# A change to a kernel

A Trainium2 kernel in raw Bass. Each change is traced through the code before it is run; then its result is given, and at the end why.

## The inputs

From the reference program:

~~~python
kernel_name = 'mk_prb_d1_jaxref_r4_09bffb'
_drawn_inputs = setup_inputs
def setup_inputs(seed: int=0):
    np.random.seed(seed)
    _w = jnp.asarray
    def _L0_attn_setup():
        import jax, jax.numpy as jnp
        import numpy as np
        import math
        N_EMBD = 512
        N_HEADS = 16
        HEAD_DIM = N_EMBD // N_HEADS
        CTX = 512
        def alibi_bias(seq_len: int, n_heads: int) -> jnp.ndarray:
            i = jnp.arange(seq_len)[:, None]
            j = jnp.arange(seq_len)[None, :]
            pos = jnp.where(j <= i, (j - i).astype(jnp.float32), 0.0)
            slopes = 2.0 ** (-8.0 / jnp.arange(1, n_heads + 1, dtype=jnp.float32))
            return slopes[:, None, None] * pos[None, :, :]
        def causal_mask(seq_len: int) -> jnp.ndarray:
            i = jnp.arange(seq_len)[:, None]
            j = jnp.arange(seq_len)[None, :]
            return jnp.where(j > i, -jnp.inf, 0.0).astype(jnp.float32)
        key = jax.random.key(seed)
        k_x, k_qkv, k_o = jax.random.split(key, 3)
        scale = 1.0 / math.sqrt(N_EMBD)
        x = jax.random.normal(k_x, (2, CTX, N_EMBD), dtype=jnp.float32)
        W_qkv = jax.random.normal(k_qkv, (N_EMBD, 3 * N_EMBD), dtype=jnp.float32) * scale
        W_o = jax.random.normal(k_o, (N_EMBD, N_EMBD), dtype=jnp.float32) * scale
        return {'x': x, 'W_qkv': W_qkv, 'W_o': W_o}
    _L0_attn_in = _L0_attn_setup()
    def _L0_ffn_setup():
        import jax, jax.numpy as jnp
        import numpy as np
        B, S, H, E = (4, 512, 512, 8)
        key = jax.random.key(seed)
        k_x, k_wg, k_w, k_b = jax.random.split(key, 4)
        x = jax.random.normal(k_x, (B, S, H), dtype=jnp.float32)
        wg = jax.random.normal(k_wg, (H, E), dtype=jnp.float32) * (1.0 / np.sqrt(H))
        W = jax.random.normal(k_w, (E, H, H), dtype=jnp.float32) * (1.0 / np.sqrt(H))
        b = jax.random.normal(k_b, (E, H), dtype=jnp.float32) * 0.01
        return {'x': x, 'wg': wg, 'W': W, 'b': b}
    _L0_ffn_in = _L0_ffn_setup()
    _d = {'L0_attn_x': _L0_attn_in['x'], 'L0_attn_W_qkv': _L0_attn_in['W_qkv'], 'L0_attn_W_o': _L0_attn_in['W_o'], 'L0_ffn_wg': _L0_ffn_in['wg'], 'L0_ffn_W': _L0_ffn_in['W'], 'L0_ffn_b': _L0_ffn_in['b']}
    _x0 = _d['L0_attn_x']
    _d['L0_attn_x'] = jax.random.normal(jax.random.fold_in(jax.random.key(seed), 1), (2, 2048, 512), dtype=_x0.dtype)
    del _x0
    return _d
def setup_inputs(seed=0):
    import zlib
    import numpy as np
    out = dict(_drawn_inputs(seed))
    spreads = {}
    factors = {'L0_ffn_b': 8.0}
    for name, (base, spread) in spreads.items():
        noise = np.random.default_rng([zlib.crc32(name.encode()), seed]).standard_normal(out[name].shape)
        drawn = base * np.exp(spread * noise) if base else spread * noise
        out[name] = jnp.asarray(drawn.astype(out[name].dtype))
    for name, factor in factors.items():
        out[name] = (out[name] * factor).astype(out[name].dtype)
    return out
~~~

## The kernel

This version passes the check below. Parts that the changes do not touch are left out, as marked.

~~~python
from contextlib import ExitStack
import numpy as np
import concourse.bass as bass
from concourse import mybir
from concourse.alu_op_type import AluOpType as ALU
F32 = mybir.dt.float32
F32R = mybir.dt.float32r
BF16 = mybir.dt.bfloat16
I32 = mybir.dt.int32
ACT = mybir.ActivationFunctionType
AX = mybir.AxisListType
P = 128
B, S, D = 2, 2048, 512
H, DH = 16, 32
E = 8
N = B * S
CH = 512
NCH = N // CH
TPC = CH // P
NT = N // P
KC = D // P
HG = P // DH
G = B * H // HG
GB = H // HG
QT = S // P
QC = S // CH
SLOT_TILES = NT + E - 1
SLOTS = (SLOT_TILES + 1) * P
Y_BUFS = 2
EPS = 1e-5
NEG = -1e30
SCALE = float(np.float32(1.0) / np.sqrt(np.float32(DH)))
SLOPES = [float(np.float32(2.0) ** (np.float32(-8.0) / np.float32(i))) for i in range(1, H + 1)]
ROW_ALIBI = 3 * DH
ROW_MAX = ROW_ALIBI + 2
ROWS = ROW_MAX + 2
ROUNDS = [(c, jb) for c in range(QC) for jb in range(TPC * (c + 1))]
NR = len(ROUNDS)
MAX_UNITS = [(i, kc, hh) for i in range(QT) for kc in range(i // TPC + 1) for hh in range(HG)]
NMU = len(MAX_UNITS)
NSU = NR * HG
S_BANKS, M_BANKS, P_SLOTS = 3, 3, 4
PAIR_OF = {}
for _r, (_c, _jb) in enumerate(ROUNDS):
    if _jb < TPC * _c:
        PAIR_OF[_r] = len(PAIR_OF) // 2
NPAIR = len(PAIR_OF) // 2
PAIR_LAST = {p: r for r, p in PAIR_OF.items()}
LAST_ROUND = [max(r for r, (cc, _) in enumerate(ROUNDS) if cc == c) for c in range(QC)]
UNIT, FOLD, TURN, SPLIT = "unit", "fold", "turn", "split"
OF_CHUNK = [[u for u, (i, _, _) in enumerate(MAX_UNITS) if i // TPC == c] for c in range(QC)]
def spread(events, rounds):
    n = len(rounds)
    return {r: events[len(events) * k // n:len(events) * (k + 1) // n] for k, r in enumerate(rounds)}
def units_of(dg, *chunks):
    return [(dg, UNIT, u) for c in chunks for u in OF_CHUNK[c]]
def plan(parts, chains):
    out = [[] for _ in range(NR)]
    for part in parts:
        for r, events in part.items():
            out[r] += events
    for dg, c, r in chains:
        out[r] = [(dg, FOLD, c), *out[r], (dg, TURN, c)]
        out[r + 1] = [(dg, SPLIT, c), *out[r + 1]]
    return out
AHEAD = 14
RATE = NMU // NR
STREAM = units_of(1, *range(QC))
EARLY = STREAM[:RATE * (NR - AHEAD)]
LATE = [(0, UNIT, u) for _, _, u in STREAM[RATE * (NR - AHEAD):]]
PLAN_MID = plan([spread(LATE, range(0, AHEAD)), spread(EARLY, range(AHEAD, NR))],
                [(0, 3, AHEAD), (1, 0, AHEAD + 4), (1, 1, AHEAD + 12), (1, 2, AHEAD + 24)])
PLAN_LAST = plan([spread(LATE, range(0, AHEAD))], [(0, 3, AHEAD)])
PLAN_BEFORE = [units_of(0, 0) + [(0, FOLD, 0)] + units_of(0, 1)[:8] + [(0, TURN, 0), (0, SPLIT, 0)] + units_of(0, 1)[8:]]
PLAN_FIRST = plan([spread(units_of(0, 2), range(0, 9)), spread(units_of(0, 3), range(9, 21)),
                   spread(units_of(1, 0, 1, 2), range(21, NR - 2)), spread(EARLY[OF_CHUNK[3][0]:], range(NR - 2, NR))],
                  [(0, 1, 0), (0, 2, 9), (0, 3, 21), (1, 0, 24), (1, 1, 30), (1, 2, NR - 2)])
def max_banks(this, before, ahead):
# ... lines 79 to 81 left out
    for k, e in enumerate(mine):
        bank = (len(mine) - 1 - k) % M_BANKS
        last = None
        if k >= M_BANKS:
            last = mine[k - M_BANKS]
        elif theirs:
            dg, kind, n = theirs[len(theirs) - 1 - bank]
            last = (dg - ahead, kind, n)
        out[e] = bank, last
    return out
BANKS_BEFORE = max_banks(PLAN_BEFORE, [], 0)
BANKS_FIRST = max_banks(PLAN_FIRST, PLAN_BEFORE, 0)
BANKS_MID = max_banks(PLAN_MID, PLAN_MID, 1)
BANKS_LAST = max_banks(PLAN_LAST, PLAN_MID, 1)
def plan_of(g, last):
    if last:
        return PLAN_LAST, BANKS_LAST
    if isinstance(g, int) and g == 0:
        return PLAN_FIRST, BANKS_FIRST
    return PLAN_MID, BANKS_MID
LEAVE_AT = {(LAST_ROUND[c] + 1) % NR: ((LAST_ROUND[c] + 1) // NR, c) for c in range(QC)}
QUARTERS = 4
INVERT_AT = {(LAST_ROUND[c] + 2 + k) % NR: ((LAST_ROUND[c] + 2 + k) // NR, c, k)
             for c in range(QC) for k in range(QUARTERS)}
Y_BEFORE_PAIR = {min([p for p in range(NPAIR) if PAIR_LAST[p] > (LAST_ROUND[c] + 2 + QUARTERS) % NR] or [NPAIR]):
# ... lines 107 to 109 left out
def wait_past(eng, sem, count):
    if not isinstance(count, int) or count > 0:
        eng.wait_ge(sem, count)
def earlier_user(u, ring, per_group):
    if u >= ring:
        return 0, u - ring
    return 1, max(v for v in range(per_group) if v % ring == u % ring)
def prenorm_alibi_attention_plus_top1_experts(nc, x, w_qkv, w_o, w_g, w_e, b_e, out):
# ... lines 118 to 120 left out
    m.q_hi_d = nc.dram_tensor("q_hi_d", [G, P, S], F32).ap()
    m.q_lo_d = nc.dram_tensor("q_lo_d", [G, P, S], F32).ap()
    m.k_hi_d = nc.dram_tensor("k_hi_d", [G, P, S], F32).ap()
    m.k_lo_d = nc.dram_tensor("k_lo_d", [G, P, S], F32).ap()
    m.v_d = nc.dram_tensor("v_d", [N, D], F32).ap()
    m.xn_d = nc.dram_tensor("xn_d", [N, D], F32).ap()
    m.y_d = nc.dram_tensor("y_d", [G, P, S], F32).ap()
    m.slot_x_d = nc.dram_tensor("slot_x_d", [SLOTS, D], F32).ap()
    m.slot_y_d = nc.dram_tensor("slot_y_d", [SLOT_TILES * P, D], F32).ap()
    m.k_rows_d = nc.dram_tensor("k_rows_d", [4, H, S], F32).ap()
    m.q_rows_d = nc.dram_tensor("q_rows_d", [6, HG, S], F32).ap()
    with ExitStack() as held:
        def sb(name, shape, dt):
            return held.enter_context(nc.sbuf_tensor(name, shape, dt))
# ... lines 135 to 145 left out
        with ExitStack() as c:
            with nc.sbuf_tensor("w_nat", [P, 2, E, KC, D], F32) as m.w_nat:
                pass
            m.q_aug = c.enter_context(nc.sbuf_tensor("q_aug", [P, 2, HG, S], F32R))
            m.k_aug = c.enter_context(nc.sbuf_tensor("k_aug", [P, 2, HG, S], F32R))
            attend(nc, m)
            right = lambda n, s, d: held.enter_context(nc.sbuf_tensor(n, s, d, side="right"))
# ... lines 153 to 157 left out
def project_and_route(nc, m):
    NQK = 2 * D // P
    NG = NQK + TPC
    BANKS = 4
    AHEAD = 6
    NV = 12
    EIGHTS = P // H
    KEYS = S // EIGHTS
    ZEROED = 2
    with ExitStack() as c:
        sb = lambda n, s, d: c.enter_context(nc.sbuf_tensor(n, s, d))
        pb = lambda n, s, d: c.enter_context(nc.psum_tensor(n, s, d))
        sem = lambda n: c.enter_context(nc.semaphore(n))
# ... lines 171 to 261 left out
        def chunk_pairs(eng, body):
            body(0, 0, True)
            body(0, 1, True)
            with eng.Fori(1, NCH // 2 - 1) as i:
                body(i, 0, True)
                body(i, 1, True)
            body(NCH // 2 - 1, 0, True)
            body(NCH // 2 - 1, 1, False)
        with nc.Block() as block:
# ... lines 271 to 307 left out
            def _(pool):
# ... lines 309 to 319 left out
                for h in range(H):
                    here = slice(h * EIGHTS, (h + 1) * EIGHTS)
                    nc.gpsimd.memset(cols_row[0:1, 0, here], SLOPES[h]).then_inc(cols_set, 1)
                    nc.gpsimd.memset(cols_row[0:1, 1, here], float(h * S)).then_inc(cols_set, 1)
                pool.wait_ge(cols_set, 2 * H)
                pool.dma_start(slope_col[:, 0:1], cols_row[0:1, 0, :]).then_inc(cols_loaded, 16)
# ... lines 326 to 416 left out
                def low_parts(ch, half):
                    for k in range(KC):
                        dve.wait_ge(tr_hi_done, ch * KC + k + 1)
                        nc.vector.tensor_tensor(xT_lo[:, half, k], trans_ps[:, k % 2], xT_hi[:, half, k].bitcast(F32),
                                                ALU.subtract).then_inc(tr_lo_done, 1)
                steps = [0]
                def step(ins):
                    steps[0] += 1
                    ins.then_inc(step_done, 1)
                    dve.wait_ge(step_done, steps[0])
                def by_tile(a):
                    return a.unsqueeze(2).to_broadcast([P, NT, E])
                v = nc.vector
                def shift_logits():
                    dve.wait_ge(made, 6)
                    step(v.tensor_copy(rank_f[:], rank_i[:]))
                    step(v.tensor_copy(full_f[:], full_i[:]))
                    dve.wait_ge(logits_ready, 1)
                    step(v.tensor_copy(lg2[:], log_ps[:, :, E:2 * E]))
                    step(v.tensor_tensor(lg[:], log_ps[:, :, 0:E], lg2[:], ALU.add))
                    step(v.tensor_reduce(col[:], lg[:], AX.X, ALU.max))
                    v.tensor_tensor(lg[:], lg[:], by_tile(col[:]), ALU.subtract).then_inc(shifted, 1)
                def gates():
                    dve.wait_ge(exp_done, 1)
                    step(v.tensor_reduce(col[:], ex[:], AX.X, ALU.add))
                    step(v.reciprocal(rcp[:], col[:]))
                    step(v.tensor_tensor(probs[:], ex[:], by_tile(rcp[:]), ALU.mult))
                    step(v.tensor_reduce(m.gate[:], probs[:], AX.X, ALU.max))
                def first_of_largest():
                    step(v.tensor_tensor(cand[:], probs[:], by_tile(m.gate[:]), ALU.is_equal))
                    step(v.tensor_tensor(cand[:], cand[:], rank_f[:].unsqueeze(1).to_broadcast([P, NT, E]), ALU.mult))
                    step(v.tensor_reduce(col[:], cand[:], AX.X, ALU.max))
                    step(v.tensor_tensor(hot[:], cand[:], by_tile(col[:]), ALU.is_equal))
                    v.tensor_copy(hot_bf[:], hot[:]).then_inc(hot_ready, 1)
# ... lines 451 to 483 left out
                def route_before(e):
                    if e == 2:
                        shift_logits()
                    elif e == 4:
                        gates()
                    elif e == 5:
                        first_of_largest()
# ... lines 491 to 520 left out
                def root_of(ch):
                    act.wait_ge(var_done, ch * NV + 7)
                    nc.scalar.activation(root[:], var_eps[:], ACT.Sqrt).then_inc(root_done, 1)
                def high_parts(ch, half):
                    for k in range(KC):
                        act.wait_ge(transposed, ch * KC + k + 1)
                        nc.scalar.activation(xT_hi[:, half, k], trans_ps[:, k % 2], ACT.Copy).then_inc(tr_hi_done, 1)
# ... lines 528 to 555 left out
            def _(pe):
                def transposes(ch, half):
                    pe.wait_ge(xn_done, (ch + 1) * TPC)
                    for k in range(KC):
                        wait_past(pe, tr_lo_done, ch * KC + k - 1)
                        for a in range(TPC):
                            last = nc.tensor.transpose(trans_ps[:, k % 2, a * P:(a + 1) * P],
                                                       xn[:, half, a, k * P:(k + 1) * P], m.ident[:])
                        last.then_inc(transposed, 1)
                def body(i, half, more):
# ... lines 566 to 573 left out
                    for n in range(NG):
                        if n == AHEAD and more:
                            transposes(ch + 1, 1 - half)
                        if n == 1 and not more:
                            pe.wait_ge(router_copied, NCH)
                            for t in range(NT):
                                turned = nc.tensor.transpose(log_ps[:, t], logT[:, t * P:(t + 1) * P], m.ident[0:2 * E, 0:2 * E])
                            turned.then_inc(logits_ready, 1)
                        if n == NQK and not more:
                            pe.wait_ge(hot_ready, 1)
                            nc.tensor.matmul(rank_ps, tri[:], hot_bf[:], start=True, stop=True)
                            nc.tensor.matmul(total_ps, ones_bf[:], hot_bf[:], start=True, stop=True).then_inc(counted, 1)
                        if n == 0:
                            wait_past(pe, copied, ch * NG)
                        elif n >= BANKS:
                            pe.wait_ge(lo_done, ch * NQK + n - BANKS + 1)
                        for k in range(KC):
                            for p, (x_part, w_part) in enumerate(((xT_hi, w_hi), (xT_lo, w_hi), (xT_hi, w_lo))):
                                if n < NQK:
                                    lhs, rhs = w_part[:, k, n * P:(n + 1) * P], x_part[:, half, k]
                                else:
                                    a = n - NQK
                                    lhs, rhs = x_part[:, half, k, a * P:(a + 1) * P], w_part[:, k, 2 * D:3 * D]
                                last = nc.tensor.matmul(group_ps[:, n % BANKS], lhs, rhs,
                                                        start=(k == 0 and p == 0), stop=(k == KC - 1 and p == 2))
                        last.then_inc(group_done, 1)
                pe.wait_ge(ident_done, 1)
# ... lines 601 to 604 left out
def attend(nc, m):
    with ExitStack() as c:
        sb = lambda n, s, d: c.enter_context(nc.sbuf_tensor(n, s, d))
        pb = lambda n, s, d: c.enter_context(nc.psum_tensor(n, s, d))
        sem = lambda n: c.enter_context(nc.semaphore(n))
        q_aug, k_aug = m.q_aug, m.k_aug
        v_sb = sb("v_sb", [P, 2, QT, P], F32)
        probs = sb("probs_sb", [P, P_SLOTS, HG, CH], F32)
# ... lines 613 to 620 left out
        y_sb, den_sb = acc_sb[:, :, 0], acc_sb[:, :, 1]
        score_ps = pb("score_ps", [P, S_BANKS, CH], F32)
        max_ps = pb("max_ps", [P, M_BANKS, CH], F32)
        acc_ps = pb("acc_ps", [P, 2, CH], F32)
        y_ps, den_ps = acc_ps[:, 0], acc_ps[:, 1]
        aug_loaded = [sem("aug_loaded0"), sem("aug_loaded1")]
        first_loaded = [sem(f"first_loaded{cc}") for cc in range(QC - 1)]
        v_loaded = [sem("v_loaded0"), sem("v_loaded1")]
        max_rows_loaded = [sem("max_rows_loaded0"), sem("max_rows_loaded1")]
        y_stored = [sem("y_stored0"), sem("y_stored1")]
        max_scored, max_taken = sem("max_scored"), sem("max_taken")
        max_blank, folded, neg_done, max_turned, max_hi_done, max_lo_done = (
            sem("max_blank"), sem("folded"), sem("neg_done"), sem("max_turned"), sem("max_hi_done"), sem("max_lo_done"))
        bias_ready, scored, exp_done, pv_done, pair_added, pair_used = (
            sem("bias_ready"), sem("scored"), sem("probs_ready"), sem("pv_done"), sem("pair_added"), sem("pair_used"))
        experts_loaded = sem("experts_loaded")
        accs_left, inverted, y_done = sem("accs_left"), sem("inverted"), sem("y_done")
        xn_loaded, slots_stored = [sem("xn_loaded0"), sem("xn_loaded1")], sem("slots_stored")
        XN_TILES = 4
        AUG = 16 * 8
        MAX_ROWS = 16 * (1 + 2 * HG)
        def groups(eng, step):
            step(0, 0, True, False)
            step(1, 1, False, False)
            with eng.Fori(1, G // 2 - 1) as i:
                step(2 * i, 0, False, False)
                step(2 * i + 1, 1, False, False)
            step(G - 2, 0, False, False)
            step(G - 1, 1, False, True)
        def base(eng, g, per_group):
            if isinstance(g, int):
                return g * per_group
            r = eng.alloc_register(f"base{nc.next_id()}")
            eng.reg_mov(r, g * per_group)
            return eng.snap(r, min_val=2 * per_group, max_val=G * per_group)
        with nc.Block() as block:
            @block.sync
            def _(sp):
                def load_qk(g, half, here, loaded):
                    gb = g % GB
                    for part, (kk, qq) in enumerate(((m.k_hi_d, m.q_hi_d), (m.k_lo_d, m.q_hi_d), (m.k_hi_d, m.q_lo_d))):
                        rows = slice(part * DH, (part + 1) * DH)
                        for aug, d in ((k_aug, kk), (q_aug, qq)):
                            sp.dma_start(aug[rows, half, :, here].bitcast(F32),
                                         d[g].rearrange("(h d) n -> d h n", d=DH)[:, :, here]).then_inc(loaded, 16)
                    sp.dma_start(k_aug[ROW_ALIBI:ROWS, half, :, here].bitcast(F32),
                                 m.k_rows_d.rearrange("r (g h) n -> g r h n", h=HG)[gb][:, :, here]).then_inc(loaded, 16)
                    sp.dma_start(q_aug[ROW_ALIBI:ROWS, half, :, here].bitcast(F32), m.q_rows_d[0:4, :, here]).then_inc(loaded, 16)
                def load(g, half):
                    wait_past(sp, pv_done, (g - 1) * NR)
                    if isinstance(g, int) and g == 1:
                        sp.wait_ge(slots_stored, 16 * NT)
                    if isinstance(g, int) and g == 0:
                        for cc in range(QC - 1):
                            load_qk(g, half, slice(cc * CH, (cc + 1) * CH), first_loaded[cc])
                    else:
                        load_qk(g, half, slice(0, S), aug_loaded[half])
                    gb = g % GB
                    v_bg = m.v_d.rearrange("(b j p) (g e) -> b g p j e", b=B, p=P, e=P)
                    sp.dma_start(v_sb[:, half], v_bg[g // GB, gb]).then_inc(v_loaded[half], 16)
                    if isinstance(g, int) and g == 0:
                        load_qk(g, half, slice(S - CH, S), aug_loaded[half])
                def max_rows(g, cc, half):
                    n, here = g * QC + cc, slice(cc * CH, (cc + 1) * CH)
                    sp.wait_ge(max_lo_done, n + 1)
                    sp.dma_start(q_aug[ROW_ALIBI:ROW_MAX, half, :, here].bitcast(F32), m.q_rows_d[4:6, :, here]).then_inc(
                        max_rows_loaded[cc % 2], 16)
                    for row, part in ((ROW_MAX, max_hi), (ROW_MAX + 1, max_lo)):
                        for hh in range(HG):
                            sp.dma_start(q_aug[row:row + 1, half, hh, here].bitcast(F32),
                                         part[hh * TPC:(hh + 1) * TPC, cc % 2].bitcast(F32)).then_inc(max_rows_loaded[cc % 2], 16)
                def y_out(g, cc):
                    sp.wait_ge(y_done, g * QC + cc + 1)
                    sp.dma_start(m.y_d[g, :, cc * CH:(cc + 1) * CH], y_sb[:, cc % 2]).then_inc(y_stored[cc % 2], 16)
                def step(g, half, first, last):
                    if first:
                        max_rows(g, 1, half)
                    elif not last:
                        load(g + 1, 1 - half)
                    else:
                        sp.wait_ge(pv_done, g * NR)
                        for e in range(E):
                            sp.dma_start(m.w_nat[:, 1 - e // (E // 2), e % (E // 2)], m.w_e[e].rearrange("(k p) n -> p k n", p=P)).then_inc(
                                experts_loaded, 16)
                    if first:
                        y_out(g, 0)
                        max_rows(g, 2, half)
                        load(g + 1, 1 - half)
                        y_out(g, 1)
                        max_rows(g, 3, half)
                        max_rows(g + 1, 0, 1 - half)
                        max_rows(g + 1, 1, 1 - half)
                        y_out(g, 2)
                        max_rows(g + 1, 2, 1 - half)
                        return
                    y_out(g - 1, QC - 1)
                    y_out(g, 0)
                    max_rows(g, 3, half)
                    if not last:
                        max_rows(g + 1, 0, 1 - half)
                    y_out(g, 1)
                    if not last:
                        max_rows(g + 1, 1, 1 - half)
                    y_out(g, 2)
                    if last:
                        y_out(g, 3)
                    else:
                        max_rows(g + 1, 2, 1 - half)
# ... lines 729 to 735 left out
            def _(pool):
                def bias_of(g, half):
                    wait_past(pool, exp_done, (g - 1) * NSU)
                    nc.gpsimd.tensor_copy(bias[:, half], m.alibi_bias[:, bass.ts(g % GB, HG * QT)]).then_inc(bias_ready, 1)
# ... lines 740 to 742 left out
                def load_rows(k):
                    t0 = k * XN_TILES
                    pool.dma_start(rows_sb[t0 // (NT // 2)][:, t0 % (NT // 2):t0 % (NT // 2) + XN_TILES],
                                   xn_t[:, t0:t0 + XN_TILES]).then_inc(xn_loaded[k % 2], 16)
                pool.wait_ge(aug_loaded[0], AUG)
                pool.wait_ge(max_rows_loaded[0], MAX_ROWS)
                load_rows(0)
                def to_slots(k):
                    if k + 1 < NT // XN_TILES:
                        load_rows(k + 1)
                    pool.wait_ge(xn_loaded[k % 2], 16 * (k // 2 + 1))
                    for t in range(k * XN_TILES, (k + 1) * XN_TILES):
                        pool.indirect_dma_start(
                            m.slot_x_d, bass.IndirectOffsetOnAxis(ap=m.slot[:, t:t + 1], axis=0),
                            rows_sb[t // (NT // 2)][:, t % (NT // 2)], None).then_inc(slots_stored, 16)
                pieces = {0: range(0, 3), 1: range(3, 4), 2: range(4, NT // XN_TILES)}
                def normalise(g, cc):
                    n = g * QC + cc
                    pool.wait_ge(inverted, (n + 1) * QUARTERS)
                    nc.gpsimd.tensor_tensor(y_sb[:, cc % 2], y_sb[:, cc % 2], den_sb[:, cc % 2], ALU.mult).then_inc(y_done, 1)
                def step(g, half, first, last):
                    if not last:
                        bias_of(g + 1, 1 - half)
                    exps, used = base(pool, g, NSU), base(pool, g, NPAIR)
                    for p in range(NPAIR + 1):
                        if p in Y_BEFORE_PAIR:
                            back, cc = Y_BEFORE_PAIR[p]
                            if not (first and back):
                                normalise(g - back, cc)
                        if p == NPAIR:
                            break
                        if first:
                            for k in pieces.get(p, []):
                                to_slots(k)
                        r1 = PAIR_LAST[p]
                        s0, s1 = (r1 - 1) % P_SLOTS, r1 % P_SLOTS
                        if not (first and p < 2):
                            pool.wait_ge(pair_used, used + (p - 1))
                        for hh in range(HG):
                            pool.wait_ge(exp_done, exps + (r1 * HG + hh + 1))
                            nc.gpsimd.tensor_tensor(pair_sum[:, p % 2, hh], probs[:, s0, hh], probs[:, s1, hh],
                                                    ALU.add).then_inc(pair_added, 1)
# ... lines 785 to 787 left out
            def _(dve):
                nc.vector.memset(neg_max[:], 0.0).then_inc(max_blank, 1)
                dve.wait_ge(max_blank, 1)
                part = part_max[:].rearrange("p (h i) k -> p h i k", h=HG)
                def take_max(u, bank, units):
                    i, kc, hh = MAX_UNITS[u]
                    w = min(CH, (i + 1) * P - kc * CH)
                    dve.wait_ge(max_scored, units + (u + 1))
                    nc.vector.tensor_reduce(part_max[:, hh * QT + i, kc:kc + 1], max_ps[:, bank, 0:w], AX.X,
                                            ALU.max).then_inc(max_taken, 1)
                def fold(g, cc, units):
                    n = g * QC + cc
                    dve.wait_ge(max_taken, units + (OF_CHUNK[cc][-1] + 1))
                    nc.vector.tensor_reduce(row_max[:].rearrange("p (h i) -> p h i", h=HG),
                                            part[:, :, cc * TPC:(cc + 1) * TPC, 0:cc + 1], AX.X, ALU.max).then_inc(folded, 1)
                    wait_past(dve, max_turned, n)
                    dve.wait_ge(folded, n + 1)
                    nc.vector.tensor_tensor(neg_max[:, 0:HG * TPC], m.max_shift[:, bass.ts(n % (GB * QC), HG * TPC)], row_max[:],
                                            ALU.subtract).then_inc(neg_done, 1)
                def low_rows(g, cc, bank):
                    dve.wait_ge(max_hi_done, g * QC + cc + 1)
                    nc.vector.tensor_tensor(max_lo[:, cc % 2], max_ps[0:HG * TPC, bank, 0:P], max_hi[:, cc % 2].bitcast(F32),
                                            ALU.subtract).then_inc(max_lo_done, 1)
                def maxima(events, banks, g, units):
                    for dg, kind, n in events:
                        if kind == UNIT:
                            take_max(n, banks[dg, kind, n][0], units[dg])
                        elif kind == FOLD:
                            fold(g + dg, n, units[dg])
                        elif kind == SPLIT:
                            low_rows(g + dg, n, banks[dg, TURN, n][0])
                def invert(g, cc, k):
                    dve.wait_ge(accs_left, g * QC + cc + 1)
                    quarter = den_sb[:, cc % 2, bass.ts(k, CH // QUARTERS)]
                    nc.vector.reciprocal(quarter, quarter).then_inc(inverted, 1)
                def step(g, half, first, last):
                    events, banks = plan_of(g, last)
                    units = base(dve, g, NMU), None if last else base(dve, g + 1, NMU)
                    for r in range(NR):
                        maxima(events[r], banks, g, units)
                        if r in INVERT_AT:
                            back, cc, k = INVERT_AT[r]
                            if not (first and back):
                                invert(g - back, cc, k)
                maxima(PLAN_BEFORE[0], BANKS_BEFORE, 0, (0, None))
# ... lines 833 to 836 left out
            def _(act):
                def maxima(events, banks, g):
                    for dg, kind, n in events:
                        if kind == SPLIT:
                            act.wait_ge(max_turned, (g + dg) * QC + n + 1)
                            wait_past(act, max_rows_loaded[n % 2], MAX_ROWS * ((g + dg) * (QC // 2) + n // 2))
                            nc.scalar.activation(max_hi[:, n % 2], max_ps[0:HG * TPC, banks[dg, TURN, n][0], 0:P],
                                                 ACT.Copy).then_inc(max_hi_done, 1)
                def leave(g, cc):
                    act.wait_ge(pv_done, g * NR + LAST_ROUND[cc] + 1)
                    wait_past(act, y_stored[cc % 2], 16 * (g * (QC // 2) + cc // 2))
                    nc.scalar.activation(acc_sb[:, cc % 2], acc_ps[:], ACT.Copy).then_inc(accs_left, 1)
                def step(g, half, first, last):
                    events, banks = plan_of(g, last)
                    act.wait_ge(bias_ready, g + 1)
                    units, rounds, adds = base(act, g, NSU), base(act, g, NR), base(act, g, NPAIR * HG)
                    for r, (cc, jb) in enumerate(ROUNDS):
                        maxima(events[r], banks, g)
                        off = max(0, jb - TPC * cc) * P
                        back, e = earlier_user(r, P_SLOTS, NR)
                        if not (first and back):
                            act.wait_ge(pv_done, rounds + (e + 1 - back * NR))
                            if e in PAIR_OF:
                                act.wait_ge(pair_added, adds + ((PAIR_OF[e] + 1 - back * NPAIR) * HG))
                        dist = jb - TPC * cc + QT - TPC
                        for hh in range(HG):
                            act.wait_ge(scored, units + (r * HG + hh + 1))
                            nc.scalar.activation(probs[:, r % P_SLOTS, hh, off:CH],
                                                 score_ps[:, (r * HG + hh) % S_BANKS, off:CH], ACT.Exp,
                                                 bias=bias[:, half, hh * QT + dist:hh * QT + dist + 1]).then_inc(exp_done, 1)
                        if r in LEAVE_AT:
                            back, done = LEAVE_AT[r]
                            if not (first and back):
                                leave(g - back, done)
                maxima(PLAN_BEFORE[0], BANKS_BEFORE, 0)
                groups(act, step)
                leave(G - 1, QC - 1)
            @block.tensor
            def _(pe):
                def bank_free(event, g, taken):
                    if event:
                        dg, kind, n = event
                        if kind == UNIT:
                            pe.wait_ge(max_taken, taken[dg] + (n + 1))
                        else:
                            pe.wait_ge(max_lo_done, (g + dg) * QC + n + 1)
                def max_unit(half, u, bank):
                    i, kc, hh = MAX_UNITS[u]
                    w = min(CH, (i + 1) * P - kc * CH)
                    diag = kc == i // TPC
                    last = nc.tensor.matmul(max_ps[:, bank, 0:w], q_aug[0:ROW_MAX, half, hh, i * P:(i + 1) * P],
                                            k_aug[0:ROW_MAX, half, hh, kc * CH:kc * CH + w], start=True, stop=not diag)
                    if diag:
                        last = nc.tensor.matmul(max_ps[:, bank, w - P:w], m.ident_bf[:], m.mask_qk[:], start=False, stop=True)
                    last.then_inc(max_scored, 1)
                def maxima(events, banks, g, half, taken):
                    for dg, kind, n in events:
                        if (dg, kind, n) == (1, UNIT, 0):
                            pe.wait_ge(aug_loaded[1 - half], AUG * ((g + 1) // 2 + 1))
                        if isinstance(g, int) and g == 0 and (dg, kind, n) == (0, UNIT, OF_CHUNK[1][0]):
                            pe.wait_ge(first_loaded[1], AUG)
                        if isinstance(g, int) and g == 0 and (dg, kind, n) == (0, UNIT, OF_CHUNK[QC - 1][0]):
                            pe.wait_ge(aug_loaded[0], AUG)
                        bank, earlier = banks[dg, kind, n]
                        bank_free(earlier, g, taken)
                        if kind == UNIT:
                            max_unit((half + dg) % 2, n, bank)
                        else:
                            pe.wait_ge(neg_done, (g + dg) * QC + n + 1)
                            nc.tensor.transpose(max_ps[:, bank, 0:P], neg_max[:], m.ident[:]).then_inc(max_turned, 1)
                def score_unit(half, r, hh, first, exps):
                    cc, jb = ROUNDS[r]
                    off = max(0, jb - TPC * cc) * P
                    diag = jb >= TPC * cc
                    u = r * HG + hh
                    back, e = earlier_user(u, S_BANKS, NSU)
                    if not (first and back):
                        pe.wait_ge(exp_done, exps + (e + 1 - back * NSU))
                    last = nc.tensor.matmul(score_ps[:, u % S_BANKS, off:CH], k_aug[0:ROWS, half, hh, jb * P:(jb + 1) * P],
                                            q_aug[0:ROWS, half, hh, cc * CH + off:(cc + 1) * CH], start=True, stop=not diag)
                    if diag:
                        last = nc.tensor.matmul(score_ps[:, u % S_BANKS, off:off + P], m.ident_bf[:], m.mask_kq[:],
                                                start=False, stop=True)
                    last.then_inc(scored, 1)
                def pair_product(p, start, adds):
                    for hh in range(HG):
                        pe.wait_ge(pair_added, adds + (p * HG + hh + 1))
                        last = nc.tensor.matmul(den_ps[hh * DH:(hh + 1) * DH, :], m.ones[:], pair_sum[:, p % 2, hh],
                                                start=start, stop=False)
                    last.then_inc(pair_used, 1)
                def probs_of(g, r, exps):
                    cc, jb = ROUNDS[r]
                    if jb == 0:
                        wait_past(pe, accs_left, g * QC + cc)
                    pe.wait_ge(exp_done, exps + (r + 1) * HG)
                def has_row_sums(r):
                    return r not in PAIR_OF or r - 2 in PAIR_LAST.values()
                def row_sums(g, r, exps, adds):
                    cc, jb = ROUNDS[r]
                    off = max(0, jb - TPC * cc) * P
                    probs_of(g, r, exps)
                    if r - 2 in PAIR_LAST.values():
                        pair_product(PAIR_OF[r - 2], ROUNDS[r - 2] == (cc, 1), adds)
                    if r not in PAIR_OF:
                        for hh in range(HG):
                            nc.tensor.matmul(den_ps[hh * DH:(hh + 1) * DH, off:CH], m.ones[:],
                                             probs[:, r % P_SLOTS, hh, off:CH], start=jb == 0, stop=r == LAST_ROUND[cc])
                def value_products(g, half, r, exps):
                    cc, jb = ROUNDS[r]
                    off = max(0, jb - TPC * cc) * P
                    if not has_row_sums(r):
                        probs_of(g, r, exps)
                    for hh in range(HG):
                        last = nc.tensor.matmul(y_ps[hh * DH:(hh + 1) * DH, off:CH],
                                                v_sb[:, half, jb, hh * DH:(hh + 1) * DH],
                                                probs[:, r % P_SLOTS, hh, off:CH], start=jb == 0, stop=r == LAST_ROUND[cc])
                    last.then_inc(pv_done, 1)
                def step(g, half, first, last):
                    if first:
                        pe.wait_ge(first_loaded[2], AUG)
                    pe.wait_ge(v_loaded[half], 16 * (g // 2 + 1))
                    exps, adds = base(pe, g, NSU), base(pe, g, NPAIR * HG)
                    taken = base(pe, g, NMU), None if last else base(pe, g + 1, NMU)
                    plan, banks = plan_of(g, last)
                    for r in range(NR + 1):
                        events = [e for e in plan[r] if e[1] in (UNIT, TURN)] if r < NR else []
                        if r < NR and ROUNDS[r][1] == 0:
                            cc = ROUNDS[r][0]
                            pe.wait_ge(max_rows_loaded[cc % 2], MAX_ROWS * (g * (QC // 2) + cc // 2 + 1))
                        for hh in range(HG):
                            if r < NR:
                                score_unit(half, r, hh, first, exps)
                            if r and hh == HG // 2 and has_row_sums(r - 1):
                                row_sums(g, r - 1, exps, adds)
                            maxima(events[len(events) * hh // HG:len(events) * (hh + 1) // HG], banks, g, half, taken)
                        if r:
                            value_products(g, half, r - 1, exps)
                pe.wait_ge(first_loaded[0], AUG)
                events = [e for e in PLAN_BEFORE[0] if e[1] in (UNIT, TURN)]
                maxima(events, BANKS_BEFORE, 0, 0, (0, None))
                groups(pe, step)
def run_experts(nc, m):
    with ExitStack() as c:
        sb = lambda n, s, d: c.enter_context(nc.sbuf_tensor(n, s, d))
        pb = lambda n, s, d: c.enter_context(nc.psum_tensor(n, s, d))
        sem = lambda n: c.enter_context(nc.semaphore(n))
        wT_hi, wT_lo = (t[:].rearrange("p a h n -> p (a h n)").rearrange("p (e k d) -> p e k d", e=E, k=KC)
                        for t in (m.q_aug, m.k_aug))
        w_nat = [m.w_nat[:, 1, e] for e in range(E // 2)] + [m.w_nat[:, 0, e] for e in range(E // 2)]
        w_order = [*range(E // 2, E), *range(E // 2)]
# ... lines 987 to 1001 left out
        NW = E * KC
        WO_AT = 1
        def is_tile(j, n):
            return isinstance(j, int) and j == n
        def tile_pairs(eng, body):
            body(0, 0, 0, True)
            body(1, 0, 1, True)
            with eng.Fori(1, SLOT_TILES // 2) as i:
                body(2 * i, i, 0, True)
                body(2 * i + 1, i, 1, True)
            body(SLOT_TILES - 1, SLOT_TILES // 2, 0, False)
        with nc.Block() as block:
# ... lines 1014 to 1016 left out
            def _(sp):
                sp.dma_start(bias_all[:], m.b_e.partition_broadcast(P)).then_inc(b_loaded, 16)
                sp.dma_start(rows[:, 0], x_t[0]).then_inc(rows_loaded[0], 16)
                sp.dma_start(rows[:, 1], x_t[1]).then_inc(rows_loaded[1], 16)
                def body(j, i, half, more):
                    if more:
                        sp.wait_ge(r_turned, j + 1)
                        sp.dma_start(rows[:, half], x_t[j + 2]).then_inc(rows_loaded[half], 16)
                tile_pairs(sp, body)
                sp.wait_ge(rows_loaded[1], 16 * (SLOT_TILES // 2 + 1))
# ... lines 1027 to 1030 left out
                def body(j, i, half, more):
                    pool.wait_ge(y_done, j + 1)
                    pool.dma_start(y_t[j], y_rows[:, half]).then_inc(y_stored[half], 16)
                    if is_tile(j, WO_AT):
                        pool.wait_ge(wo_lo_done, 1)
                        pool.dma_start(m.yT[:, 0], y_chunk(m, 0)).then_inc(y_loaded, 16)
# ... lines 1037 to 1045 left out
                def high_part(j, half):
                    act.wait_ge(r_turned, j + 1)
                    wait_past(act, prod_done, j - 1)
                    nc.scalar.activation(rT_hi[:, half], turn_ps[:, half].rearrange("p (k n) -> p k n", n=P),
                                         ACT.Copy).then_inc(r_hi_done, 1)
                def body(j, i, half, more):
                    if more:
                        high_part(j + 1, 1 - half)
                    if is_tile(j, WO_AT):
                        act.wait_ge(wo_loaded, 16)
                        nc.scalar.activation(m.wo_hi[:], m.yT[:, 0], ACT.Copy).then_inc(wo_hi_done, 1)
# ... lines 1057 to 1067 left out
                def low_part(j, half):
                    dve.wait_ge(r_hi_done, j + 1)
                    nc.vector.tensor_tensor(rT_lo[:, half], turn_ps[:, half].rearrange("p (k n) -> p k n", n=P),
                                            rT_hi[:, half].bitcast(F32), ALU.subtract).then_inc(r_lo_done, 1)
                def body(j, i, half, more):
                    if more:
                        low_part(j + 1, 1 - half)
                    e = dve.value_load(m.tile_expert[0:1, bass.ds(j, 1)], min_val=0, max_val=E - 1)
                    dve.wait_ge(prod_done, j + 1)
                    wait_past(dve, y_stored[half], 16 * i)
                    nc.vector.tensor_tensor(y_rows[:, half], prod_ps[:, half], bias_all[:, e], ALU.add).then_inc(y_done, 1)
                    if is_tile(j, WO_AT):
                        dve.wait_ge(wo_hi_done, 1)
                        nc.vector.tensor_tensor(m.wo_lo[:], m.yT[:, 0], m.wo_hi[:].bitcast(F32),
                                                ALU.subtract).then_inc(wo_lo_done, 1)
# ... lines 1083 to 1096 left out
                def turn_rows(j, i, half):
                    pe.wait_ge(rows_loaded[half], 16 * (i + 1))
                    wait_past(pe, r_lo_done, j - 1)
                    for k in range(KC):
                        last = nc.tensor.transpose(turn_ps[:, half, k * P:(k + 1) * P], rows[:, half, k * P:(k + 1) * P],
                                                   m.ident[:])
                    last.then_inc(r_turned, 1)
                def body(j, i, half, more):
                    if more:
                        turn_rows(j + 1, i + half, 1 - half)
                    e = pe.value_load(m.tile_expert[0:1, bass.ds(j, 1)], min_val=0, max_val=E - 1)
                    pe.wait_ge(r_lo_done, j + 1)
                    wait_past(pe, y_done, j - 1)
                    for k in range(KC):
                        for p, (r_part, w_part) in enumerate(((rT_hi, wT_hi), (rT_lo, wT_hi), (rT_hi, wT_lo))):
                            last = nc.tensor.matmul(prod_ps[:, half], r_part[:, half, k], w_part[:, e, k],
                                                    start=(k == 0 and p == 0), stop=(k == KC - 1 and p == 2))
                    last.then_inc(prod_done, 1)
                turn_rows(0, 0, 0)
                tile_pairs(pe, body)
def y_chunk(m, ch):
    return m.y_d.rearrange("(b g) p (c n) -> b c p g n", b=B, n=CH)[ch // QC, ch % QC]
def combine(nc, m):
    BUFS = 4
    with ExitStack() as c:
        sb = lambda n, s, d: c.enter_context(nc.sbuf_tensor(n, s, d))
        pb = lambda n, s, d: c.enter_context(nc.psum_tensor(n, s, d))
        sem = lambda n: c.enter_context(nc.semaphore(n))
# ... lines 1125 to 1142 left out
                def load_x(ch):
                    wait_past(sp, added, (ch - BUFS + 1) * TPC)
                    sp.dma_start(x_sb[:, ch % BUFS], x_c[ch]).then_inc(x_loaded[ch % BUFS], 16)
                def load_y(ch):
                    sp.wait_ge(yT_lo_done, ch - Y_BUFS + 1)
                    sp.dma_start(m.yT[:, ch % Y_BUFS], y_chunk(m, ch)).then_inc(yT_loaded[ch % Y_BUFS], 16)
# ... lines 1149 to 1161 left out
            def _(pool):
                for ch in range(NCH):
                    wait_past(pool, out_done, (ch - BUFS + 1) * TPC)
                    for a in range(TPC):
                        pool.indirect_dma_start(
                            e_sb[:, ch % BUFS, a], None, m.slot_y_d,
                            bass.IndirectOffsetOnAxis(ap=m.slot[:, bass.ds(ch * TPC + a, 1)], axis=0)).then_inc(
                                e_loaded[ch % BUFS], 16)
            @block.scalar
            def _(act):
                for ch in range(NCH):
                    if ch >= Y_BUFS:
                        act.wait_ge(yT_loaded[ch % Y_BUFS], 16 * (ch // Y_BUFS))
                    wait_past(act, attn_done, (ch - 1) * TPC)
                    nc.scalar.activation(yT_hi[:, ch % 2], m.yT[:, ch % Y_BUFS], ACT.Copy).then_inc(yT_hi_done, 1)
            @block.vector
            def _(dve):
                def low_part(ch):
                    dve.wait_ge(yT_hi_done, ch + 1)
                    nc.vector.tensor_tensor(yT_lo[:, ch % 2], m.yT[:, ch % Y_BUFS], yT_hi[:, ch % 2].bitcast(F32),
                                            ALU.subtract).then_inc(yT_lo_done, 1)
# ... lines 1183 to 1200 left out
            def _(pe):
                for ch in range(NCH):
                    pe.wait_ge(yT_lo_done, ch + 1)
                    for a in range(TPC):
                        n = ch * TPC + a
                        wait_past(pe, added, n + 1 - 2 * TPC)
                        for k in range(KC):
                            for p, (y_part, w_part) in enumerate(((yT_hi, m.wo_hi), (yT_lo, m.wo_hi), (yT_hi, m.wo_lo))):
                                last = nc.tensor.matmul(attn_ps[:, n % (2 * TPC)], y_part[:, ch % 2, k, a * P:(a + 1) * P],
                                                        w_part[:, k], start=(k == 0 and p == 0), stop=(k == KC - 1 and p == 2))
                        last.then_inc(attn_done, 1)
def kernel(**inputs):
# ... lines 1213 to 1217 left out
    for name in names:
        a = np.ascontiguousarray(inputs[name])
        arrays[f"in_{name}"] = a
        args.append(nc.dram_tensor(f"in_{name}", a.shape, mybir.dt.from_np(a.dtype), kind="ExternalInput").ap())
    args.append(nc.dram_tensor("out_rows", (B, S, D), F32, kind="ExternalOutput").ap())
# ... lines 1223 to 1226 left out
~~~

## The check

Each version is built for the chip and then run in the instruction-level simulator with its race detector on. The run must end, and the outputs must be finite and agree with the reference within bounds. A version can fail by a data race, a semaphore race, a deadlock, NaN or inf, wrong values, a read of memory that it has not written, or a refusal by the build. The simulator fills memory that was never written with NaN and refuses most reads of bytes that still belong to an earlier tile.

## Change 1, to the kernel above

~~~diff
--- before.py
+++ after.py
@@ -34,6 +34,7 @@
 ROW_ALIBI = 3 * DH
 ROW_MAX = ROW_ALIBI + 2
 ROWS = ROW_MAX + 2
+PAD_ROWS = P - ROWS
 ROUNDS = [(c, jb) for c in range(QC) for jb in range(TPC * (c + 1))]
 NR = len(ROUNDS)
 MAX_UNITS = [(i, kc, hh) for i in range(QT) for kc in range(i // TPC + 1) for hh in range(HG)]
@@ -634,10 +635,12 @@
         bias_ready, scored, exp_done, pv_done, pair_added, pair_used = (
             sem("bias_ready"), sem("scored"), sem("probs_ready"), sem("pv_done"), sem("pair_added"), sem("pair_used"))
         experts_loaded = sem("experts_loaded")
+        pad_zeroed = [sem("pad_zeroed0"), sem("pad_zeroed1")]
         accs_left, inverted, y_done = sem("accs_left"), sem("inverted"), sem("y_done")
         xn_loaded, slots_stored = [sem("xn_loaded0"), sem("xn_loaded1")], sem("slots_stored")
         XN_TILES = 4
         AUG = 16 * 8
+        PADS = 16 * 2
         MAX_ROWS = 16 * (1 + 2 * HG)
         def groups(eng, step):
             step(0, 0, True, False)
@@ -666,12 +669,18 @@
                     sp.dma_start(k_aug[ROW_ALIBI:ROWS, half, :, here].bitcast(F32),
                                  m.k_rows_d.rearrange("r (g h) n -> g r h n", h=HG)[gb][:, :, here]).then_inc(loaded, 16)
                     sp.dma_start(q_aug[ROW_ALIBI:ROWS, half, :, here].bitcast(F32), m.q_rows_d[0:4, :, here]).then_inc(loaded, 16)
+                def zero_pad(half, here, zeroed):
+                    zeros = m.q_rows_d[2][:, here].partition_broadcast(PAD_ROWS)
+                    for aug in (k_aug, q_aug):
+                        sp.dma_start(aug[ROWS:P, half, :, here].bitcast(F32), zeros).then_inc(zeroed, 16)
                 def load(g, half):
                     wait_past(sp, pv_done, (g - 1) * NR)
                     if isinstance(g, int) and g == 1:
                         sp.wait_ge(slots_stored, 16 * NT)
+                        zero_pad(half, slice(0, S), pad_zeroed[half])
                     if isinstance(g, int) and g == 0:
                         for cc in range(QC - 1):
+                            zero_pad(half, slice(cc * CH, (cc + 1) * CH), first_loaded[cc])
                             load_qk(g, half, slice(cc * CH, (cc + 1) * CH), first_loaded[cc])
                     else:
                         load_qk(g, half, slice(0, S), aug_loaded[half])
@@ -679,6 +688,7 @@
                     v_bg = m.v_d.rearrange("(b j p) (g e) -> b g p j e", b=B, p=P, e=P)
                     sp.dma_start(v_sb[:, half], v_bg[g // GB, gb]).then_inc(v_loaded[half], 16)
                     if isinstance(g, int) and g == 0:
+                        zero_pad(half, slice(S - CH, S), pad_zeroed[half])
                         load_qk(g, half, slice(S - CH, S), aug_loaded[half])
                 def max_rows(g, cc, half):
                     n, here = g * QC + cc, slice(cc * CH, (cc + 1) * CH)
@@ -884,8 +894,8 @@
                     i, kc, hh = MAX_UNITS[u]
                     w = min(CH, (i + 1) * P - kc * CH)
                     diag = kc == i // TPC
-                    last = nc.tensor.matmul(max_ps[:, bank, 0:w], q_aug[0:ROW_MAX, half, hh, i * P:(i + 1) * P],
-                                            k_aug[0:ROW_MAX, half, hh, kc * CH:kc * CH + w], start=True, stop=not diag)
+                    last = nc.tensor.matmul(max_ps[:, bank, 0:w], q_aug[:, half, hh, i * P:(i + 1) * P],
+                                            k_aug[:, half, hh, kc * CH:kc * CH + w], start=True, stop=not diag)
                     if diag:
                         last = nc.tensor.matmul(max_ps[:, bank, w - P:w], m.ident_bf[:], m.mask_qk[:], start=False, stop=True)
                     last.then_inc(max_scored, 1)
@@ -893,10 +903,13 @@
                     for dg, kind, n in events:
                         if (dg, kind, n) == (1, UNIT, 0):
                             pe.wait_ge(aug_loaded[1 - half], AUG * ((g + 1) // 2 + 1))
+                            if isinstance(g, int) and g == 0:
+                                pe.wait_ge(pad_zeroed[1], PADS)
                         if isinstance(g, int) and g == 0 and (dg, kind, n) == (0, UNIT, OF_CHUNK[1][0]):
-                            pe.wait_ge(first_loaded[1], AUG)
+                            pe.wait_ge(first_loaded[1], AUG + PADS)
                         if isinstance(g, int) and g == 0 and (dg, kind, n) == (0, UNIT, OF_CHUNK[QC - 1][0]):
                             pe.wait_ge(aug_loaded[0], AUG)
+                            pe.wait_ge(pad_zeroed[0], PADS)
                         bank, earlier = banks[dg, kind, n]
                         bank_free(earlier, g, taken)
                         if kind == UNIT:
@@ -912,8 +925,8 @@
                     back, e = earlier_user(u, S_BANKS, NSU)
                     if not (first and back):
                         pe.wait_ge(exp_done, exps + (e + 1 - back * NSU))
-                    last = nc.tensor.matmul(score_ps[:, u % S_BANKS, off:CH], k_aug[0:ROWS, half, hh, jb * P:(jb + 1) * P],
-                                            q_aug[0:ROWS, half, hh, cc * CH + off:(cc + 1) * CH], start=True, stop=not diag)
+                    last = nc.tensor.matmul(score_ps[:, u % S_BANKS, off:CH], k_aug[:, half, hh, jb * P:(jb + 1) * P],
+                                            q_aug[:, half, hh, cc * CH + off:(cc + 1) * CH], start=True, stop=not diag)
                     if diag:
                         last = nc.tensor.matmul(score_ps[:, u % S_BANKS, off:off + P], m.ident_bf[:], m.mask_kq[:],
                                                 start=False, stop=True)
@@ -953,7 +966,7 @@
                     last.then_inc(pv_done, 1)
                 def step(g, half, first, last):
                     if first:
-                        pe.wait_ge(first_loaded[2], AUG)
+                        pe.wait_ge(first_loaded[2], AUG + PADS)
                     pe.wait_ge(v_loaded[half], 16 * (g // 2 + 1))
                     exps, adds = base(pe, g, NSU), base(pe, g, NPAIR * HG)
                     taken = base(pe, g, NMU), None if last else base(pe, g + 1, NMU)
@@ -971,7 +984,7 @@
                             maxima(events[len(events) * hh // HG:len(events) * (hh + 1) // HG], banks, g, half, taken)
                         if r:
                             value_products(g, half, r - 1, exps)
-                pe.wait_ge(first_loaded[0], AUG)
+                pe.wait_ge(first_loaded[0], AUG + PADS)
                 events = [e for e in PLAN_BEFORE[0] if e[1] in (UNIT, TURN)]
                 maxima(events, BANKS_BEFORE, 0, 0, (0, None))
                 groups(pe, step)
~~~

### Trace

1. The hunks, in order.
- `PAD_ROWS = P - ROWS`: DH = 32, ROW_ALIBI = 96, ROW_MAX = 98, ROWS = 100, PAD_ROWS = 28.
- New semaphores `pad_zeroed0/1`; `PADS = 32`.
- `zero_pad`: two SP DMAs from `q_rows_d[2]` into partitions 100:128 of `k_aug` and `q_aug`.
- `load`: g = 0 pads chunks 0..2 on `first_loaded[cc]` and chunk 3 on `pad_zeroed[0]`; g = 1 pads all of half 1 on `pad_zeroed[1]`.
- `max_unit`: operands go from rows `0:ROW_MAX` (98) to all 128.
- `maxima`: new `pad_zeroed` waits; `first_loaded[1]` raised to AUG + PADS.
- `score_unit`: operands go from `0:ROWS` (100) to all 128.
- The waits on `first_loaded[2]` and `first_loaded[0]` raised to AUG + PADS.

2. Semaphore counts. `load_qk` issues 3·2 + 2 = 8 DMAs, 128 = AUG. `zero_pad` adds 2 DMAs, 32. Each `first_loaded[cc]` ends at 160, and all three waits read 160, the full total. `pad_zeroed[0]` gets 32 once at g = 0, `pad_zeroed[1]` gets 32 once at g = 1; both waits are 32. `aug_loaded` is not touched, so `AUG * ((g + 1) // 2 + 1)` and the Pool wait on `aug_loaded[0]` keep their meaning. Can a partial count meet a wait? No, every threshold on `first_loaded` and `pad_zeroed` equals the sum of all increments.

3. Deadlock? PE waits on `pad_zeroed[1]` at event (1, UNIT, 0) of g = 0, directly behind the wait on `aug_loaded[1]`. SP issues that padding after `slots_stored` and before `load_qk(1, …)`, with no wait between them. Anything that lets `aug_loaded[1]` fill has issued the padding. The same holds for `pad_zeroed[0]` beside `aug_loaded[0]`. No new cycle.

4. The padding DMAs as operands. Source `q_rows_d[2][:, here]` is [4, 512] or [4, 2048], broadcast to [28, 4, n]; the destination `aug[100:128, half, :, here]` has that shape and is bitcast to F32, so nothing casts on the SP queue. The Trainium skill, DMA: Bandwidth & Descriptors, allows a source to repeat. Is row 2 zero? The lines that fill `q_rows_d` are left out. The row is written before `attend`, since `load_qk` reads `q_rows_d[0:4]`; it lands in `q_aug` row 98 as the stand-in for the max. If it is zero, rows 100:128 add nothing. If it were a constant c, each score gains 28c² in both matmuls, a uniform shift. The padding itself does not decide the result.

5. Order of padding and readers. Chunks 0 and 1 of half 0 are read by `PLAN_BEFORE` after the 160 waits. Chunk 2 follows the wait at the top of `step`. Chunk 3 is first read by unit `OF_CHUNK[3][0]`, behind `pad_zeroed[0]`. Later loads write rows 0:100 only, so the padding stays. At g = 1 the padding sits behind the `slots_stored` wait, like the load of the same half. `score_unit` adds only rows 100:128 to its reads, and those are covered.

6. `max_unit` gains more than the padding: going from `0:98` to `0:128` also takes rows 98 and 99, `ROW_MAX` and `ROW_MAX + 1`. Who writes them in `q_aug`? First `load_qk`, `q_aug[ROW_ALIBI:ROWS] <- q_rows_d[0:4]`; then `max_rows`, `q_aug[row:row + 1, half, hh, here] <- max_hi / max_lo` for chunk cc, after `sp.wait_ge(max_lo_done, n + 1)`. Does a max unit of chunk cc read columns that `max_rows(g, cc)` writes unordered? The unit reads q columns `i*P:(i+1)*P` with `i // TPC == cc`. The chain is `max_scored` → `take_max` → `fold` (waits `max_taken` for the last unit of the chunk) → `neg_done` → transpose → `max_turned` → `max_hi_done` → `max_lo_done` → SP. All reads of the chunk finish before the write. Rows 96:98, rewritten by the same function, already relied on this chain. Units of other chunks read other columns. So the units see the stand-in rows, never the max.

7. Reload for g + 2. `load` waits `pv_done >= (g - 1) * NR`, so the group that last used the half has finished its rounds and its `max_rows` writes were waited for by PE on `max_rows_loaded`. The reload resets rows 96:100 to `q_rows_d[0:4]` and PE waits on `aug_loaded`. For g = 1 → load(2, half 0): wait `pv_done >= 40` (NR = 4+8+12+16 = 40), then `aug_loaded[0]` reaches 256, and PE at g = 1 waits `AUG * (2 // 2 + 1)` = 256. At g = 6, load(7): `aug_loaded[1]` total 4·128 = 512, wait `AUG * (7 // 2 + 1)` = 512. Closed for middle and last trips.

8. Value of the two extra rows in the max product: `q_rows_d[2:4]` times `k_rows_d[2:4]`. The k rows multiply the max parts in `score_unit`, so they are finite. The q rows' fill is left out; they are loaded already by the passing code, so they are written. The diff takes row 2 as zeros; a finite constant there would shift the subtracted maximum, which cancels between `y_ps` and `den_ps` unless large. No fault follows from the printed lines.

9. Aliasing. `w_nat` is allocated and released before `q_aug`/`k_aug`: 2·8·4·512·4 B = 128 KiB? `q_aug` is 2·4·2048·4 B = 64 KiB and `k_aug` 64 KiB, together 128 KiB; `w_nat` is 2·8·4·512·4 = 131072 B, the same range. On the last step SP writes `m.w_nat[:, 1 - e // 4, e % 4]`, all 128 partitions, after `pv_done >= g * NR`. Index [1, 0..3] is bytes 64..96 KiB, `k_aug` half 0; index [0, 0..3] is bytes 0..32 KiB, `q_aug` half 0. The last group g = 7 uses half 1, so its padding is intact. Half 0 was last read by group 6, whose PE reads end before `pv_done` = 280; the max units for group 6 are earlier still. `PLAN_LAST` has only dg = 0 events. The new reads of rows 100:128 share that order.

10. Matmul legality: contraction over 128 partitions from partition 0, F32R on both sides as before, outputs unchanged in bank and width. `run_experts` reuses `q_aug`/`k_aug` in a later block and overwrites them. No SBUF or PSUM growth; two more semaphores.

11. Weighing. Counts match, no cycle appears, every new byte read has a writer and a wait. The riskiest new access is `max_unit` reading rows 98:100 of `q_aug`, closed against `max_rows` by `sp.wait_ge(max_lo_done, n + 1)` and against the reload by the `aug_loaded` wait. The remaining doubt is the unseen content of `q_rows_d[2:4]` and the padding of half 1 over memory whose earlier use is left out, guarded by `slots_stored`. The forecast is a pass.

Verdict before the run: it passes the check (chance of passing: 80 in 100).

### Result

The version passed the check. It also gave the right result on a Trainium2 chip.

## Why change 1 passed

A near version failed with a semaphore race:

~~~text
SemaphoreRace: PE (I-11136) waits for semaphore $178 pad_zeroed0 >= 32, which can be met by SP (I-2998) (incremented it to 16), SP (I-2999) (incremented it to 32) and also by SP (I-3008) (incremented it to 48), SP (I-3009) (incremented it to 64): on hardware the wait may pass after either.
~~~

From that version to this one:

~~~diff
--- before.py
+++ after.py
@@ -670,16 +670,16 @@
                                  m.k_rows_d.rearrange("r (g h) n -> g r h n", h=HG)[gb][:, :, here]).then_inc(loaded, 16)
                     sp.dma_start(q_aug[ROW_ALIBI:ROWS, half, :, here].bitcast(F32), m.q_rows_d[0:4, :, here]).then_inc(loaded, 16)
-                def zero_pad(half, here):
+                def zero_pad(half, here, zeroed):
                     zeros = m.q_rows_d[2][:, here].partition_broadcast(PAD_ROWS)
                     for aug in (k_aug, q_aug):
-                        sp.dma_start(aug[ROWS:P, half, :, here].bitcast(F32), zeros).then_inc(pad_zeroed[half], 16)
+                        sp.dma_start(aug[ROWS:P, half, :, here].bitcast(F32), zeros).then_inc(zeroed, 16)
                 def load(g, half):
                     wait_past(sp, pv_done, (g - 1) * NR)
                     if isinstance(g, int) and g == 1:
                         sp.wait_ge(slots_stored, 16 * NT)
-                        zero_pad(half, slice(0, S))
+                        zero_pad(half, slice(0, S), pad_zeroed[half])
                     if isinstance(g, int) and g == 0:
                         for cc in range(QC - 1):
-                            zero_pad(half, slice(cc * CH, (cc + 1) * CH))
+                            zero_pad(half, slice(cc * CH, (cc + 1) * CH), first_loaded[cc])
                             load_qk(g, half, slice(cc * CH, (cc + 1) * CH), first_loaded[cc])
                     else:
@@ -689,5 +689,5 @@
                     sp.dma_start(v_sb[:, half], v_bg[g // GB, gb]).then_inc(v_loaded[half], 16)
                     if isinstance(g, int) and g == 0:
-                        zero_pad(half, slice(S - CH, S))
+                        zero_pad(half, slice(S - CH, S), pad_zeroed[half])
                         load_qk(g, half, slice(S - CH, S), aug_loaded[half])
                 def max_rows(g, cc, half):
@@ -907,9 +907,8 @@
                                 pe.wait_ge(pad_zeroed[1], PADS)
                         if isinstance(g, int) and g == 0 and (dg, kind, n) == (0, UNIT, OF_CHUNK[1][0]):
-                            pe.wait_ge(first_loaded[1], AUG)
-                            pe.wait_ge(pad_zeroed[0], 2 * PADS)
+                            pe.wait_ge(first_loaded[1], AUG + PADS)
                         if isinstance(g, int) and g == 0 and (dg, kind, n) == (0, UNIT, OF_CHUNK[QC - 1][0]):
                             pe.wait_ge(aug_loaded[0], AUG)
-                            pe.wait_ge(pad_zeroed[0], QC * PADS)
+                            pe.wait_ge(pad_zeroed[0], PADS)
                         bank, earlier = banks[dg, kind, n]
                         bank_free(earlier, g, taken)
@@ -968,6 +967,5 @@
                 def step(g, half, first, last):
                     if first:
-                        pe.wait_ge(first_loaded[2], AUG)
-                        pe.wait_ge(pad_zeroed[0], 3 * PADS)
+                        pe.wait_ge(first_loaded[2], AUG + PADS)
                     pe.wait_ge(v_loaded[half], 16 * (g // 2 + 1))
                     exps, adds = base(pe, g, NSU), base(pe, g, NPAIR * HG)
@@ -987,6 +985,5 @@
                         if r:
                             value_products(g, half, r - 1, exps)
-                pe.wait_ge(first_loaded[0], AUG)
-                pe.wait_ge(pad_zeroed[0], PADS)
+                pe.wait_ge(first_loaded[0], AUG + PADS)
                 events = [e for e in PLAN_BEFORE[0] if e[1] in (UNIT, TURN)]
                 maxima(events, BANKS_BEFORE, 0, 0, (0, None))
~~~

The easiest place to break was the counting of the new padding DMAs. The rule comes from the Trainium skill, DMA: Bandwidth & Descriptors: when DMAs in flight share a semaphore, a partial threshold can be filled by a later DMA's early increments, so only the full count proves the data landed. Here each threshold is the semaphore's total. `zero_pad(half, slice(cc * CH, (cc + 1) * CH), first_loaded[cc])` brings each `first_loaded[cc]` to 8·16 + 2·16 = 160, waited as `AUG + PADS`, and each `pad_zeroed` receives one pair, 32 = `PADS`.

The near version sent all four chunks' padding to `pad_zeroed[half]`, 128 in all for half 0, and waited for `PADS`, `2 * PADS`, `3 * PADS` and `QC * PADS`. The message names the wait for 32: met by I-2998 and I-2999, or with I-3008 and I-3009, the pads of chunks 0 and 1 (the eight instruction numbers between the pairs match the eight DMAs of `load_qk`), which SP issues with no wait between. A count of 32 then does not by itself show that rows `ROWS:P` of chunk 0 have landed; no run of that version on a chip is shown.

The widened `max_unit` read of rows 98 and 99 is ordered before the overwrite in `max_rows` by `sp.wait_ge(max_lo_done, n + 1)`.

The trace in hindsight. Step 2 decided it: every threshold equals the total of its increments (160 three times, 32 twice), the property the near version lacked. Steps 4 and 8 rested on left-out lines, the fill of `q_rows_d[2:4]`; step 5 took `slots_stored` as the guard of half 1 without the lines that place its earlier occupant; step 9 took `w_nat` to start where `q_aug` does, which the printed lines suggest but do not state; step 10's overwrite in `run_experts` is left out too. The pass with the race detector on and the right result on the chip settle both doubts of step 11 for these inputs, without showing that row 2 is exactly zero.

To carry over. When a change adds DMAs that are issued back to back with no wait between them, add up every increment on each semaphore and check that each wait counts every increment that is ordered neither after the wait nor after the increments that the wait counts; a running multiple over DMAs in flight together does not. When a matmul operand is widened to more partitions, list every row gained and find its writers and the waits on both sides.
